# First full version of a fused cross-attention and top-2 expert FFN block in hand-synchronised Bass, with overlaid SBUF regions and a sorted-slot expert loop

A Trainium2 kernel in raw Bass, reviewed for correctness before it was run.

## The reference

~~~python
import numpy as np
import jax
import jax.numpy as jnp
def _softmax(x, axis=-1):
    return jax.nn.softmax(x, axis=axis)
def _gelu(x):
    return jax.nn.gelu(x, approximate=True)
def _silu(x):
    return jax.nn.silu(x)
def _sigmoid(x):
    return jax.nn.sigmoid(x)
def _layernorm(x, axis=-1, eps=1e-05):
    m = jnp.mean(x, axis=axis, keepdims=True)
    v = jnp.var(x, axis=axis, keepdims=True)
    return (x - m) / jnp.sqrt(v + eps)
def _scatter_add(tgt, idx, src, axis=0):
    return tgt.at[idx].add(src)
def _segment_sum(src, seg, n):
    return jax.ops.segment_sum(src, seg, n)
kernel_name = 'mk_xattn_ffn_d1_seqx_r4_265f0b'
def setup_inputs(seed: int=0):
    np.random.seed(seed)
    _w = jnp.asarray
    def _rec_inputs():
        import jax
        import jax.numpy as jnp
        _rk = jax.random.key(seed)
        x = 7.22e-05 + 1 * jax.random.normal(jax.random.fold_in(_rk, 1), (8, 112, 512), jnp.float32)
        _lenS = 112 - jax.random.randint(jax.random.fold_in(_rk, 7), (8,), 0, max(1, 112 // 4) + 1, jnp.int32)
        _lenS2 = 375 - jax.random.randint(jax.random.fold_in(_rk, 8), (8,), 0, max(1, 375 // 4) + 1, jnp.int32)
        _ctx_512P = jax.random.normal(jax.random.fold_in(_rk, 11), (8, 16, 128), jnp.float32)
        _ctx_512c = jax.random.dirichlet(jax.random.fold_in(_rk, 511), 0.3 * jnp.ones((16,), jnp.float32), (8, 375))
        _ctx_512t = jnp.einsum('bsk,bkd->bsd', _ctx_512c, _ctx_512P)
        _ctx_512t = _ctx_512t * jax.lax.rsqrt(jnp.mean(jnp.square(_ctx_512t)) + 1e-12) * 0.953939
        ctx_512 = -0.000514642 + 1.00011 * (_ctx_512t + 0.3 * jax.random.normal(jax.random.fold_in(_rk, 611), (8, 375, 128), jnp.float32))
        return (x, ctx_512)
    x, ctx_512 = _rec_inputs()
    def _L0_xattn_setup():
        import jax, jax.numpy as jnp
        import numpy as np
        B, S, H, NH, L = (2, 512, 512, 16, 128)
        HD = H // NH
        key = jax.random.key(seed)
        k1, k2, k3, k4, k5 = jax.random.split(key, 5)
        scale = 0.02
        return {'q': jax.random.normal(k1, (B, S, H), dtype=jnp.float32), 'latent_kv': jax.random.normal(k2, (B, S, L), dtype=jnp.float32), 'Wq': jax.random.normal(k3, (H, H), dtype=jnp.float32) * scale, 'Wkv_expand': jax.random.normal(k4, (2 * H, L), dtype=jnp.float32) * scale, 'Wout': jax.random.normal(k5, (H, H), dtype=jnp.float32) * scale}
    _L0_xattn_all = _L0_xattn_setup()
    _L0_xattn_in = {k: v for k, v in _L0_xattn_all.items() if k in ('Wq', 'Wkv_expand', 'Wout')}
    del _L0_xattn_all
    def _L0_ffn_setup():
        import jax, jax.numpy as jnp
        import numpy as np
        TOP_K = 2
        key = jax.random.key(seed)
        ks = jax.random.split(key, 6)
        B, S, H, F, E = (1, 512, 512, 352, 8)
        Fs = 2 * F
        std = jnp.float32(0.02)
        return {'hidden_states': jax.random.normal(ks[0], (B, S, H), jnp.float32), 'gate_weight': jax.random.normal(ks[1], (E, H), jnp.float32) * std, 'gate_up_weights': jax.random.normal(ks[2], (E, 2 * F, H), jnp.float32) * std, 'down_weights': jax.random.normal(ks[3], (E, H, F), jnp.float32) * std, 'shared_gate_up': jax.random.normal(ks[4], (2 * Fs, H), jnp.float32) * std, 'shared_down': jax.random.normal(ks[5], (H, Fs), jnp.float32) * std}
    _L0_ffn_all = _L0_ffn_setup()
    _L0_ffn_in = {k: v for k, v in _L0_ffn_all.items() if k in ('gate_weight', 'gate_up_weights', 'down_weights', 'shared_gate_up', 'shared_down')}
    del _L0_ffn_all
    return {'x': x, 'ctx_512': ctx_512, 'L0_xattn_Wq': _L0_xattn_in['Wq'], 'L0_xattn_Wkv_expand': _L0_xattn_in['Wkv_expand'], 'L0_xattn_Wout': _L0_xattn_in['Wout'], 'L0_ffn_gate_weight': _L0_ffn_in['gate_weight'], 'L0_ffn_gate_up_weights': _L0_ffn_in['gate_up_weights'], 'L0_ffn_down_weights': _L0_ffn_in['down_weights'], 'L0_ffn_shared_gate_up': _L0_ffn_in['shared_gate_up'], 'L0_ffn_shared_down': _L0_ffn_in['shared_down']}
def reference(x, ctx_512, L0_xattn_Wq, L0_xattn_Wkv_expand, L0_xattn_Wout, L0_ffn_gate_weight, L0_ffn_gate_up_weights, L0_ffn_down_weights, L0_ffn_shared_gate_up, L0_ffn_shared_down):
    import jax
    import jax.numpy as jnp
    def _L0_xattn_ref(q, latent_kv, Wq, Wkv_expand, Wout):
        import jax, jax.numpy as jnp
        import numpy as np
        B, S, H, NH, L = (2, 512, 512, 16, 128)
        HD = H // NH
        b, sq, _ = q.shape
        sk = latent_kv.shape[1]
        qp = q @ Wq.T
        kv = latent_kv @ Wkv_expand.T
        k, v = jnp.split(kv, 2, axis=-1)
        qh = qp.reshape(b, sq, NH, HD).transpose(0, 2, 1, 3)
        kh = k.reshape(b, sk, NH, HD).transpose(0, 2, 1, 3)
        vh = v.reshape(b, sk, NH, HD).transpose(0, 2, 1, 3)
        inv_sqrt_d = 1.0 / jnp.sqrt(jnp.float32(HD))
        scores = jnp.einsum('bhqd,bhkd->bhqk', qh, kh) * inv_sqrt_d
        causal = jnp.tril(jnp.ones((sq, sk), dtype=bool))
        scores = jnp.where(causal, scores, jnp.finfo(scores.dtype).min)
        attn = jax.nn.softmax(scores, axis=-1)
        out = jnp.einsum('bhqk,bhkd->bhqd', attn, vh)
        out = out.transpose(0, 2, 1, 3).reshape(b, sq, H)
        return out @ Wout.T
    def _L0_ffn_ref(hidden_states, gate_weight, gate_up_weights, down_weights, shared_gate_up, shared_down):
        import jax, jax.numpy as jnp
        import numpy as np
        TOP_K = 2
        B, S, H = hidden_states.shape
        E, twoF, _ = gate_up_weights.shape
        F = twoF // 2
        T = B * S
        x = hidden_states.reshape(T, H)
        logits = x @ gate_weight.T
        scores = jax.nn.softmax(logits, axis=-1)
        topk_w, topk_idx = jax.lax.top_k(scores, TOP_K)
        combine = jnp.zeros((T, E), x.dtype).at[jnp.arange(T)[:, None], topk_idx].add(topk_w)
        gu = jnp.einsum('th,efh->tef', x, gate_up_weights)
        act = jax.nn.silu(gu[..., :F]) * gu[..., F:]
        y = jnp.einsum('tef,te,ehf->th', act, combine, down_weights)
        Fs = shared_gate_up.shape[0] // 2
        sgu = x @ shared_gate_up.T
        sact = jax.nn.silu(sgu[:, :Fs]) * sgu[:, Fs:]
        y = y + sact @ shared_down.T
        return y.reshape(B, S, H)
    x = x + _L0_xattn_ref(_layernorm(x, axis=-1), ctx_512, L0_xattn_Wq, L0_xattn_Wkv_expand, L0_xattn_Wout)
    x = x + _L0_ffn_ref(_layernorm(x, axis=-1), L0_ffn_gate_weight, L0_ffn_gate_up_weights, L0_ffn_down_weights, L0_ffn_shared_gate_up, L0_ffn_shared_down)
    return x
_drawn_inputs = setup_inputs
def setup_inputs(seed=0):
    import zlib
    import numpy as np
    out = dict(_drawn_inputs(seed))
    spreads = {}
    factors = {'L0_xattn_Wq': 8.0,
     'L0_ffn_gate_weight': 5.505,
     'L0_ffn_gate_up_weights': 4.622,
     'L0_ffn_down_weights': 4.645,
     'L0_ffn_shared_gate_up': 3.661,
     'L0_ffn_shared_down': 3.662}
    for name, (base, spread) in spreads.items():
        noise = np.random.default_rng([zlib.crc32(name.encode()), seed]).standard_normal(out[name].shape)
        drawn = base * np.exp(spread * noise) if base else spread * noise
        out[name] = jnp.asarray(drawn.astype(out[name].dtype))
    for name, factor in factors.items():
        out[name] = (out[name] * factor).astype(out[name].dtype)
    return out
~~~

## The kernel

A first version; none has passed the check yet.

The kernel runs both layers in one launch. Eight batches of attention are software-pipelined over five engines, followed by the shared FFN in four token blocks. Routing builds one-hot picks and prefix counts on the PE, then scatters tokens into 21 expert-pure tiles of 128 rows. An expert loop reads its weights at a register offset. Because of the causal mask, only the first 112 context rows are loaded. SBUF is stretched by placing attention scratch, routing scratch and loop buffers inside regions that expert weights or other data occupy at other times.

~~~python
import numpy as np
import concourse.bass as bass
from concourse import mybir
from concourse.alu_op_type import AluOpType as ALU
ACT = mybir.ActivationFunctionType
F32 = mybir.dt.float32
U32 = mybir.dt.uint32
I32 = mybir.dt.int32
AX = mybir.AxisListType
P = 128
LN_EPS = 1e-5
MASKED = -3.0e38
class SbufMap:
    def __init__(self, nc):
        self.nc = nc
        self.at = -(-nc.sbuf_base // 32) * 32
    def region(self, nbytes):
        start, self.at = self.at, self.at + -(-nbytes // 32) * 32
        assert self.at <= self.nc.sbuf_usable_end, self.at
        return start
    def tensor(self, name, shape, dtype=F32):
        return self.inside([self.region(4 * int(np.prod(shape[1:]))), None], name, shape, dtype)
    def inside(self, cursor, name, shape, dtype=F32):
        nbytes = -(-4 * int(np.prod(shape[1:])) // 32) * 32
        t = self.nc.alloc_sbuf_tensor_at(name, shape, dtype, offset=cursor[0])
        cursor[0] += nbytes
        assert cursor[1] is None or cursor[0] <= cursor[1], name
        return t
def build(nc, x, ctxT, wqT, wkvT, woT, gateT, guT, dnT, sguT, sdnT, out):
    NB, SQ, H = x.shape
    L = ctxT.shape[0]
    C = H // P
    HD = 32
    NH = H // HD
    R = P // HD
    E = guT.shape[0]
    F = dnT.shape[1]
    FS = sdnT.shape[0]
    T = NB * SQ
    TOPK = 2
    NT = (TOPK * T + E * (P - 1)) // P
    FK = [(k, min(P, F - k)) for k in range(0, F, P)]
    FSK = [(k, min(P, FS - k)) for k in range(0, FS, P)]
    NQ = 4
    TQ = T // NQ
    BQ = NB // NQ
    SCALE = float(np.float32(1.0) / np.sqrt(np.float32(HD)))
    assert L == P and NT == 21 and NB == 8 and R == 4 and TQ == BQ * SQ
    m = SbufMap(nc)
    GU, DN = C * 2 * F, len(FK) * H
    w_exp_at = m.region(4 * E * (GU + DN))
    w_gu = nc.alloc_sbuf_tensor_at("w_gu", [P, E * GU], F32, offset=w_exp_at)
    w_dn = nc.alloc_sbuf_tensor_at("w_dn", [P, E * DN], F32, offset=w_exp_at + 4 * E * GU)
    w_shared_at = m.region(4 * (C * 2 * FS + len(FSK) * H))
    shared = [w_shared_at, m.at]
    w_sgu = m.inside(shared, "w_sgu", [P, C, 2 * FS])
    w_sdn = m.inside(shared, "w_sdn", [P, len(FSK), H])
    xres = m.tensor("xres", [SQ, NB, H])
    x2nT_at = m.region(4 * C * T)
    x2nT = nc.alloc_sbuf_tensor_at("x2nT", [P, C, T], F32, offset=x2nT_at)
    ident = m.tensor("ident", [P, P])
    w_gate = m.tensor("w_gate", [P, C, E])
    small = [m.at, nc.sbuf_usable_end]
    att = [w_exp_at + 4 * 2 * GU, w_exp_at + 4 * E * GU]
    w_q = m.inside(att, "w_q", [P, C, H])
    w_kv = m.inside(att, "w_kv", [P, 2 * H])
    w_o = m.inside(att, "w_o", [P, C, H])
    ctx_b = m.inside(att, "ctx_b", [P, SQ])
    mask = m.inside(att, "mask", [SQ, C, SQ])
    xn = m.inside(att, "xn", [SQ, H])
    xnT = m.inside(att, "xnT", [P, C, SQ])
    qT = m.inside(att, "qT", [P, C, SQ])
    kT = m.inside(att, "kT", [P, C, SQ])
    v_sb = m.inside(att, "v_sb", [SQ, H])
    score = [m.inside(att, f"score{r}", [SQ, C, SQ]) for r in range(R)]
    prob = [m.inside(att, f"prob{r}", [SQ, C, SQ]) for r in range(R)]
    probT = [m.inside(att, f"probT{r}", [SQ, C, SQ]) for r in range(R)]
    o_sb = m.inside(att, "o_sb", [SQ, H])
    oT = m.inside(att, "oT", [P, C, SQ])
    zeros = m.inside(att, "zeros", [P, H])
    keep = [w_exp_at + 4 * E * GU + 4 * 2 * DN, w_shared_at]
    x2n = m.inside(keep, "x2n", [SQ, H])
    x2n_all = m.inside(keep, "x2n_all", [SQ, NB, H])
    loop = [x2nT_at, x2nT_at + 4 * C * T]
    xsT = m.inside(loop, "xsT", [P, C, P])
    silu_e = m.inside(loop, "silu_e", [P, F])
    act_e = m.inside(loop, "act_e", [P, F])
    actT_e = m.inside(loop, "actT_e", [P, len(FK), P])
    y_sb = m.inside(loop, "y_sb", [P, H])
    gath = [w_shared_at, m.at]
    y_tok = m.inside(gath, "y_tok", [SQ, NB, TOPK, H])
    sb = lambda name, shape, dtype=F32: m.inside(small, name, shape, dtype)
    silu_s = [sb(f"silu_s{i}", [P, TQ]) for i in range(2)]
    actT_s = sb("actT_s", [P, len(FSK), TQ])
    xs_in = sb("xs_in", [P, H])
    negmax = sb("negmax", [SQ, R, C])
    rowsum = sb("rowsum", [SQ, NH])
    rrow = sb("rrow", [SQ, NH])
    bn1, mv1, var1, rstd1 = (sb(n, [SQ, k]) for n, k in (("bn1", 6), ("mv1", 2), ("var1", 1), ("rstd1", 1)))
    bn2, mv2, var2, rstd2 = (sb(n, [SQ, k]) for n, k in (("bn2", 6), ("mv2", 2), ("var2", 1), ("rstd2", 1)))
    minus_half = sb("minus_half", [SQ, 1])
    sb = lambda name, shape, dtype=F32: m.inside(keep, name, shape, dtype)
    tri = sb("tri", [SQ, SQ])
    ones = sb("ones", [SQ, P])
    down8 = sb("down8", [SQ, NB, E])
    below = sb("below", [P, E, E])
    thresh = sb("thresh", [P, E, T // P])
    tile_no = sb("tile_no", [1, NT, E])
    rt = lambda name: sb(name, [SQ, NB, E])
    logit, pexp, prb, eq, cand, oh1, oh2, prb2 = (rt(n) for n in "logit pexp prb eq cand oh1 oh2 prb2".split())
    rv = lambda name: sb(name, [SQ, NB])
    lmax, lsum, lrec, first1, first2 = (rv(n) for n in "lmax lsum lrec first1 first2".split())
    topw = m.inside(small, "topw", [SQ, TOPK, NB])
    picked = sb("picked", [SQ, NB + 1, E])
    before = sb("before", [SQ, NB + 1, E])
    count = sb("count", [P, E])
    over = sb("over", [P, E, T // P])
    tiles = sb("tiles", [P, E])
    tilesb = sb("tilesb", [P, E, E])
    base = sb("base", [P, E])
    slot = rt("slot")
    slot1 = rt("slot1")
    slot2 = rt("slot2")
    slot_i = m.inside(small, "slot_i", [SQ, TOPK, NB], U32)
    started = sb("started", [1, NT, E])
    eid_f = sb("eid_f", [1, NT])
    eid = m.inside(small, "eid", [1, NT], I32)
    bank = [nc.alloc_psum_tensor(f"bank{i}", [P, 512], F32) for i in range(8)]
    S = bank[0:4]
    A, B, CC, D = bank[4:8]
    xs_dram = nc.dram_tensor("xs_dram", [NT * P, H], F32, kind="Internal")
    ys_dram = nc.dram_tensor("ys_dram", [NT * P, H], F32, kind="Internal")
    names = ("const sel x0 xrest wq wkv wo wgate ctx zero zt sh we0 we1 wlate "
             "st1 rs1a rs1b ve1 xn T1 xnT Q QT K KT V Vs S ms mask exp PT PTa PTd O rr On OTp OT op x1 st2 bs2 bs1 rs2a rs2b "
             "ve2 x2n cp T2 x2T lg rt lexp tripe trip rank base pos scat sg ssil sact sdn sres "
             "rtc xin Tx xsT eg esil eact Ta aT edn ey yst gat fin out").split()
    s = {n: nc.alloc_semaphore(f"s_{n}") for n in names}
    s_gat = [nc.alloc_semaphore(f"s_gat{b}") for b in range(NB)]
    def chunked(b, n=H):
        return b[0:SQ, 0:n]
    with nc.Block() as block:
        @block.sync
        def _(sp):
            sp.dma_start(xres[:, 0, :], x[0]).then_inc(s["x0"], 16)
            sp.dma_start(ctx_b[:, :], ctxT[:, 0, 0:SQ]).then_inc(s["ctx"], 16)
            sp.dma_start(w_q[:, :, :], wqT.rearrange("(c p) d -> p c d", p=P)).then_inc(s["wq"], 16)
            sp.dma_start(w_kv[:, :], wkvT).then_inc(s["wkv"], 16)
            sp.dma_start(xres[:, 1:NB, :], x[1:NB].rearrange("b q d -> q b d")).then_inc(s["xrest"], 16)
            sp.dma_start(w_o[:, :, :], woT.rearrange("(c p) d -> p c d", p=P)).then_inc(s["wo"], 16)
            sp.dma_start(w_gate[:, :, :], gateT).then_inc(s["wgate"], 16)
            sp.wait_ge(s["zt"], 1)
            sp.dma_start(xs_dram[:, :].rearrange("(n p) d -> p n d", p=P),
                         zeros[:, :].unsqueeze(1).to_broadcast([P, NT, H])).then_inc(s["zero"], 16)
            sp.dma_start(w_sgu[:, :, :], sguT).then_inc(s["sh"], 16)
            whole = FS // P * P
            sp.dma_start(w_sdn[:, 0:whole // P, :],
                         sdnT[0:whole, :].rearrange("(k p) d -> p k d", p=P)).then_inc(s["sh"], 16)
            sp.dma_start(w_sdn[0:FS - whole, whole // P, :], sdnT[whole:FS, :]).then_inc(s["sh"], 16)
            def load_gu(e, sem):
                sp.dma_start(w_gu[:, e * GU:(e + 1) * GU], guT[e].rearrange("p c f -> p (c f)")).then_inc(sem, 16)
            def load_dn(e, sem):
                k2 = F // P * P
                at = w_dn[:, e * DN:(e + 1) * DN].rearrange("p (k d) -> p k d", d=H)
                sp.dma_start(at[:, 0:k2 // P, :],
                             dnT[e, 0:k2, :].rearrange("(k p) d -> p k d", p=P)).then_inc(sem, 16)
                sp.dma_start(at[0:F - k2, k2 // P, :], dnT[e, k2:F, :]).then_inc(sem, 16)
            with sp.Fori(1, NB) as b:
                sp.wait_ge(s["V"], b)
                sp.dma_start(ctx_b[:, :], ctxT[:, bass.ds(b, 1), 0:SQ]).then_inc(s["ctx"], 16)
            for e in range(2):
                load_gu(e, s["we0"])
                load_dn(e, s["we0"])
            sp.wait_ge(s["op"], NB)
            sp.wait_ge(s["zero"], 16)
            for e in range(2, E):
                load_gu(e, s["we0"])
            sp.wait_ge(s["pos"], 3)
            sp.wait_ge(s["scat"], 16 * TOPK * NB)
            for e in range(2, E):
                load_dn(e, s["we0"])
            def load_x(i):
                sp.dma_start(xs_in[:, :], xs_dram[bass.ds(i * P, P), :]).then_inc(s["xin"], 16)
            def store_y(i):
                sp.dma_start(ys_dram[bass.ds(i * P, P), :], y_sb[:, :]).then_inc(s["yst"], 16)
            load_x(0)
            sp.wait_ge(s["Tx"], 1)
            load_x(1)
            with sp.Fori(1, NT - 1) as i:
                sp.wait_ge(s["Tx"], i + 1)
                load_x(i + 1)
                sp.wait_ge(s["ey"], i)
                store_y(i - 1)
            for i in (NT - 2, NT - 1):
                sp.wait_ge(s["ey"], i + 1)
                store_y(i)
            for b in range(NB):
                sp.wait_ge(s["fin"], b + 1)
                sp.dma_start(out[b], xres[:, b, :]).then_inc(s["out"], 16)
            sp.wait_ge(s["out"], 16 * NB)
        @block.gpsimd
        def _(pool):
            cnt = [0]
            def own(ins):
                cnt[0] += 1
                ins.then_inc(s["sel"], 1)
                pool.wait_ge(s["sel"], cnt[0])
            own(pool.memset(ident[:, :], 0.0))
            pool.affine_select(out=ident[:, :], in_=ident[:, :], compare_op=ALU.not_equal, fill=1.0, base=0,
                               pattern=[[-1, P]], channel_multiplier=1).then_inc(s["const"], 1)
            pool.memset(minus_half[:, :], -0.5).then_inc(s["const"], 1)
            pool.memset(zeros[:, :], 0.0).then_inc(s["zt"], 1)
            own(pool.memset(mask[:, :, :], 0.0))
            pool.affine_select(out=mask[:, :, :], in_=mask[:, :, :], compare_op=ALU.is_ge, fill=MASKED, base=0,
                               pattern=[[0, C], [-1, SQ]], channel_multiplier=1).then_inc(s["const"], 1)
            pool.wait_ge(s["const"], 3)
            def rstd(n, stats, var, rs, mv, own_sem, done):
                pool.wait_ge(s[stats], n + 1)
                pool.tensor_scalar(var[:, :], mv[:, 1:2], LN_EPS, 1.0, ALU.add, ALU.mult).then_inc(s[own_sem], 1)
                pool.wait_ge(s[own_sem], n + 1)
                pool.tensor_tensor(rs[:, :], var[:, :], minus_half[:, :], ALU.pow).then_inc(s[done], 1)
            def rstd1_(n):
                rstd(n, "st1", var1, rstd1, mv1, "rs1a", "rs1b")
            def rstd2_(n):
                rstd(n, "st2", var2, rstd2, mv2, "rs2a", "rs2b")
                pool.wait_ge(s["x2n"], n + 1)
                pool.tensor_copy(x2n_all[:, bass.ds(n, 1), :], x2n[:, :].unsqueeze(1)).then_inc(s["cp"], 1)
            rstd1_(0)
            rstd1_(1)
            rstd1_(2)
            own(pool.memset(tri[:, :], 1.0))
            own(pool.affine_select(out=tri[:, :], in_=tri[:, :], compare_op=ALU.is_gt, fill=0.0, base=0,
                                   pattern=[[1, SQ]], channel_multiplier=-1))
            own(pool.memset(ones[:, :], 1.0))
            own(pool.iota(down8[:, :, :], [[0, NB], [-1, E]], base=E, channel_multiplier=0,
                          allow_small_or_imprecise_dtypes=True))
            own(pool.memset(below[:, :, :], 1.0))
            own(pool.affine_select(out=below[:, :, :], in_=below[:, :, :], compare_op=ALU.is_gt, fill=0.0, base=0,
                                   pattern=[[1, E], [-1, E]], channel_multiplier=0))
            own(pool.iota(thresh[:, :, :], [[0, E], [P, T // P]], base=0, channel_multiplier=0,
                          allow_small_or_imprecise_dtypes=True))
            own(pool.iota(tile_no[:, :, :], [[1, NT], [0, E]], base=0, channel_multiplier=0,
                          allow_small_or_imprecise_dtypes=True))
            pool.memset(before[:, 0:1, :], 0.0).then_inc(s["const"], 1)
            with pool.Fori(1, NB - 2) as b:
                rstd2_(b - 1)
                rstd1_(b + 2)
            for n in range(NB - 3, NB):
                rstd2_(n)
            pool.wait_ge(s["zero"], 16)
            pool.wait_ge(s["cp"], NB)
            pool.wait_ge(s["pos"], 2)
            for b in range(NB):
                for k in range(TOPK):
                    pool.indirect_dma_start(
                        out=xs_dram[:, :], out_offset=bass.IndirectOffsetOnAxis(ap=slot_i[:, k, b:b + 1], axis=0),
                        in_=x2n_all[:, b, :], in_offset=None).then_inc(s["scat"], 16)
            pool.wait_ge(s["yst"], 16 * NT)
            for b in range(NB):
                for k in range(TOPK):
                    pool.indirect_dma_start(
                        out=y_tok[:, b, k, :], out_offset=None, in_=ys_dram[:, :],
                        in_offset=bass.IndirectOffsetOnAxis(ap=slot_i[:, k, b:b + 1], axis=0)).then_inc(s_gat[b], 16)
        @block.tensor
        def _(pe):
            def transposes(dst, src, n=C):
                for c in range(n):
                    ins = pe.transpose(dst[:, c * SQ:(c + 1) * SQ], src[:, c * P:(c + 1) * P], ident[0:SQ, 0:SQ])
                return ins
            def t1(n):
                pe.wait_ge(s["xn"], n + 1)
                transposes(A, xn).then_inc(s["T1"], 1)
            def q_proj(n):
                pe.wait_ge(s["xnT"], n + 1)
                for j in range(C):
                    for c in range(C):
                        ins = pe.matmul(A[:, j * SQ:(j + 1) * SQ], w_q[:, c, j * P:(j + 1) * P], xnT[:, c, :],
                                        start=c == 0, stop=c == C - 1)
                ins.then_inc(s["Q"], 1)
            def k_proj(n):
                pe.wait_ge(s["ctx"], 16 * n + 16)
                for j in range(C):
                    ins = pe.matmul(CC[:, j * SQ:(j + 1) * SQ], w_kv[:, j * P:(j + 1) * P], ctx_b[:, :],
                                    start=True, stop=True)
                ins.then_inc(s["K"], 1)
            def v_proj(n):
                pe.matmul(B[0:SQ, :], ctx_b[:, :], w_kv[:, H:2 * H], start=True, stop=True).then_inc(s["V"], 1)
            def out_proj(n):
                pe.wait_ge(s["OT"], n + 1)
                for c in range(C):
                    ins = pe.matmul(B[0:SQ, :], oT[:, c, :], w_o[:, c, :], start=c == 0, stop=c == C - 1)
                ins.then_inc(s["op"], 1)
            def t2(n):
                pe.wait_ge(s["x2n"], n + 1)
                transposes(CC, x2n).then_inc(s["T2"], 1)
            def step(b, first=False, second=False, last=False):
                pe.wait_ge(s["QT"], b + 1)
                pe.wait_ge(s["KT"], b + 1)
                if not first:
                    pe.wait_ge(s["mask"], R * b)
                for c in range(C):
                    for r in range(R):
                        rows = slice(HD * r, HD * (r + 1))
                        ins = pe.matmul(S[r][0:SQ, c * SQ:(c + 1) * SQ], qT[rows, c, :], kT[rows, c, :],
                                        start=True, stop=True)
                        if c == C - 1:
                            ins.then_inc(s["S"], 1)
                if not first:
                    pe.wait_ge(s["OT"], b)
                if not last:
                    t1(b + 1)
                if not first:
                    pe.wait_ge(s["Vs"], b + 1)
                    if second:
                        pe.wait_ge(s["wo"], 16)
                    out_proj(b - 1)
                if not last:
                    q_proj(b + 1)
                if not first and not second:
                    pe.wait_ge(s["x2T"], b - 1)
                if not last:
                    k_proj(b + 1)
                for r in range(R):
                    pe.wait_ge(s["exp"], R * b + r + 1)
                    if r == 0 and not last:
                        pe.wait_ge(s["QT"], b + 2)
                    if r == 1 and not last:
                        pe.wait_ge(s["KT"], b + 2)
                    if r == 2:
                        pe.wait_ge(s["PTa"], 2 * b + 1)
                    if r == 3:
                        pe.wait_ge(s["PTd"], 2 * b + 1)
                    for c in range(C):
                        ins = pe.transpose((A, CC)[r % 2][0:SQ, c * SQ:(c + 1) * SQ], prob[r][:, c, :],
                                           ident[0:SQ, 0:SQ])
                    ins.then_inc(s["PT"], 1)
                pe.wait_ge(s["PTa"], 2 * b + 2)
                pe.wait_ge(s["PTd"], 2 * b + 2)
                pe.wait_ge(s["Vs"], b + 1)
                for h in range(NH):
                    cols = slice(h * HD, (h + 1) * HD)
                    ins = pe.matmul(D[0:SQ, cols], probT[h % R][:, h // R, :], v_sb[:, cols], start=True, stop=True)
                ins.then_inc(s["O"], 1)
                if not last:
                    if not first:
                        pe.wait_ge(s["x1"], b)
                    v_proj(b + 1)
                pe.wait_ge(s["On"], b + 1)
                transposes(A, o_sb).then_inc(s["OTp"], 1)
                if not first:
                    t2(b - 1)
            pe.wait_ge(s["const"], 3)
            t1(0)
            pe.wait_ge(s["wq"], 16)
            q_proj(0)
            pe.wait_ge(s["wkv"], 16)
            k_proj(0)
            v_proj(0)
            step(0, first=True)
            step(1, second=True)
            with pe.Fori(2, NB - 1) as b:
                step(b)
            step(NB - 1, last=True)
            pe.wait_ge(s["x1"], NB - 1)
            out_proj(NB - 1)
            def shared_block(q):
                for j, (k, w) in enumerate(FSK):
                    n = len(FSK) * q + j
                    G, U = S[j % 2], S[2 + j % 2]
                    if j >= 2:
                        pe.wait_ge(s["sact"], n - 1)
                    for dst, f0 in ((G, k), (U, FS + k)):
                        for c in range(C):
                            ins = pe.matmul(dst[0:w, 0:TQ], w_sgu[:, c, f0:f0 + w], x2nT[:, c, bass.ds(q * TQ, TQ)],
                                            start=c == 0, stop=c == C - 1)
                    ins.then_inc(s["sg"], 1)
                for t in range(BQ):
                    dst = (A, D)[t]
                    for j, (k, w) in enumerate(FSK):
                        if t == 0:
                            pe.wait_ge(s["sact"], len(FSK) * q + j + 1)
                        ins = pe.matmul(dst[0:SQ, :], actT_s[0:w, j, t * SQ:(t + 1) * SQ], w_sdn[0:w, j, :],
                                        start=j == 0, stop=j == len(FSK) - 1)
                    ins.then_inc(s["sdn"], 1)
            pe.wait_ge(s["sh"], 48)
            pe.wait_ge(s["mask"], R * NB)
            pe.wait_ge(s["x2T"], BQ)
            shared_block(0)
            t2(NB - 1)
            pe.wait_ge(s["x2T"], NB)
            pe.wait_ge(s["wgate"], 16)
            for b in range(NB):
                for c in range(C):
                    ins = pe.matmul(B[0:SQ, b * E:(b + 1) * E], x2nT[:, c, b * SQ:(b + 1) * SQ], w_gate[:, c, :],
                                    start=c == 0, stop=c == C - 1)
            ins.then_inc(s["lg"], 1)
            pe.wait_ge(s["sres"], BQ)
            shared_block(1)
            pe.wait_ge(s["trip"], 1)
            pe.matmul(B[0:SQ, 0:NB * E], tri[:, :], picked[:, 0:NB, :], start=True, stop=False)
            pe.matmul(B[0:SQ, 0:NB * E], ones[:, 0:SQ], before[:, 0:NB, :], start=False, stop=True).then_inc(s["rank"], 1)
            pe.matmul(CC[:, 0:E], ones[:, :], before[:, NB, :], start=True, stop=True).then_inc(s["rank"], 1)
            with pe.Fori(2, NQ) as q:
                pe.wait_ge(s["sres"], BQ * q)
                shared_block(q)
            def gate_up(i):
                pe.wait_ge(s["xsT"], i + 1)
                e = pe.value_load(eid[0:1, bass.ds(i, 1)], min_val=0, max_val=E - 1)
                for dst, f0 in ((S[0], 0), (S[1], F)):
                    for c in range(C):
                        ins = pe.matmul(dst[:, 0:F], xsT[:, c, :], w_gu[:, bass.ds(e * GU + (c * 2 * F + f0), F)],
                                        start=c == 0, stop=c == C - 1)
                    ins.then_inc(s["eg"], 1)
            def t_x(i):
                pe.wait_ge(s["xin"], 16 * i + 16)
                for c in range(C):
                    ins = pe.transpose(S[2][:, c * P:(c + 1) * P], xs_in[:, c * P:(c + 1) * P], ident[:, :])
                ins.then_inc(s["Tx"], 1)
            def down(i):
                pe.wait_ge(s["aT"], i + 1)
                e = pe.value_load(eid[0:1, bass.ds(i, 1)], min_val=0, max_val=E - 1)
                for j, (k, w) in enumerate(FK):
                    ins = pe.matmul(A[:, :], actT_e[0:w, j, :], w_dn[0:w, bass.ds(e * DN + j * H, H)],
                                    start=j == 0, stop=j == len(FK) - 1)
                ins.then_inc(s["edn"], 1)
            def t_act(i):
                pe.wait_ge(s["eact"], i + 1)
                for j, (k, w) in enumerate(FK):
                    ins = pe.transpose(S[3][0:w, j * P:(j + 1) * P], act_e[:, k:k + w], ident[:, :])
                ins.then_inc(s["Ta"], 1)
            pe.wait_ge(s["sres"], NB)
            t_x(0)
            pe.wait_ge(s["pos"], 3)
            pe.wait_ge(s["we0"], 16 * 3 * E)
            gate_up(0)
            t_x(1)
            t_act(0)
            gate_up(1)
            t_x(2)
            down(0)
            t_act(1)
            with pe.Fori(2, NT - 1) as i:
                gate_up(i)
                t_x(i + 1)
                pe.wait_ge(s["ey"], i - 1)
                down(i - 1)
                t_act(i)
            gate_up(NT - 1)
            pe.wait_ge(s["ey"], NT - 2)
            down(NT - 2)
            t_act(NT - 1)
            pe.wait_ge(s["ey"], NT - 1)
            down(NT - 1)
        @block.scalar
        def _(act):
            def copy_out(dst, src, sem):
                act.activation(dst, src, ACT.Copy).then_inc(s[sem], 1)
            def as_chunks(b, w=SQ, p=P):
                return b[0:p, 0:C * w].rearrange("p (c q) -> p c q", c=C)
            def put_xnT(n):
                act.wait_ge(s["T1"], n + 1)
                copy_out(xnT[:, :, :], as_chunks(A), "xnT")
            def put_qT(n):
                act.wait_ge(s["Q"], n + 1)
                copy_out(qT[:, :, :], as_chunks(A), "QT")
            def put_v(n):
                act.wait_ge(s["V"], n + 1)
                copy_out(v_sb[:, :], B[0:SQ, :], "Vs")
            def put_x2T(n):
                act.wait_ge(s["T2"], n + 1)
                copy_out(x2nT[:, :, bass.ds(n * SQ, SQ)], as_chunks(CC), "x2T")
            def exps(b, r):
                act.wait_ge(s["mask"], R * b + r + 1)
                for c in range(C):
                    h = R * c + r
                    ins = act.activation(prob[r][:, c, :], score[r][:, c, :], ACT.Exp, bias=negmax[:, r, c:c + 1],
                                         accum_out=rowsum[:, h:h + 1])
                ins.then_inc(s["exp"], 1)
            def put_pT(b, r):
                act.wait_ge(s["PT"], R * b + r + 1)
                copy_out(probT[r][:, :, :], as_chunks(A, p=SQ), "PTa")
            def step(b, first=False, last=False):
                if not last:
                    put_xnT(b + 1)
                exps(b, 0)
                exps(b, 1)
                if not last:
                    put_qT(b + 1)
                exps(b, 2)
                exps(b, 3)
                put_pT(b, 0)
                put_pT(b, 2)
                if not last:
                    put_v(b + 1)
                act.wait_ge(s["OTp"], b + 1)
                copy_out(oT[:, :, :], as_chunks(A), "OT")
                if not first:
                    put_x2T(b - 1)
            put_xnT(0)
            put_qT(0)
            put_v(0)
            step(0, first=True)
            with act.Fori(1, NB - 1) as b:
                step(b)
            step(NB - 1, last=True)
            def shared_silu(q):
                for j, (k, w) in enumerate(FSK):
                    act.wait_ge(s["sg"], len(FSK) * q + j + 1)
                    act.activation(silu_s[j % 2][0:w, :], S[j % 2][0:w, 0:TQ], ACT.Silu).then_inc(s["ssil"], 1)
            shared_silu(0)
            put_x2T(NB - 1)
            act.wait_ge(s["rt"], 1)
            act.activation(pexp[:, :, :], logit[:, :, :], ACT.Exp).then_inc(s["lexp"], 1)
            shared_silu(1)
            with act.Fori(2, NQ) as q:
                shared_silu(q)
            def put_xsT(i):
                act.wait_ge(s["Tx"], i + 1)
                copy_out(xsT[:, :, :], as_chunks(S[2], w=P), "xsT")
            def silu(i):
                act.wait_ge(s["eg"], 2 * i + 1)
                act.activation(silu_e[:, :], S[0][:, 0:F], ACT.Silu).then_inc(s["esil"], 1)
            def put_y(i, wait=True):
                act.wait_ge(s["edn"], i + 1)
                if wait:
                    act.wait_ge(s["yst"], 16 * i)
                copy_out(y_sb[:, :], A[:, :], "ey")
            act.wait_ge(s["sdn"], NB)
            put_xsT(0)
            silu(0)
            put_xsT(1)
            silu(1)
            put_xsT(2)
            put_y(0, wait=False)
            with act.Fori(2, NT - 1) as i:
                silu(i)
                put_xsT(i + 1)
                put_y(i - 1)
            silu(NT - 1)
            put_y(NT - 2)
            put_y(NT - 1)
        @block.vector
        def _(dve):
            def stats(n, bn, mv, own_sem, done):
                dve.bn_stats(bn[:, :], xres[:, bass.ds(n, 1), :].rearrange("q b d -> q (b d)")).then_inc(s[own_sem], 1)
                dve.wait_ge(s[own_sem], n + 1)
                dve.bn_aggr(mv[:, :], bn[:, :]).then_inc(s[done], 1)
            def apply(n, dst, mv, rs, ready, done):
                dve.wait_ge(s[ready], n + 1)
                dve.tensor_scalar(dst[:, :], xres[:, bass.ds(n, 1), :].rearrange("q b d -> q (b d)"),
                                  mv[:, 0:1], rs[:, 0:1], ALU.subtract, ALU.mult).then_inc(s[done], 1)
            def norm1(n):
                stats(n, bn1, mv1, "bs1", "st1")
                apply(n, xn, mv1, rstd1, "rs1b", "xn")
            def put_kT(n):
                dve.wait_ge(s["K"], n + 1)
                dve.tensor_copy(kT[:, :, :], CC[:, 0:C * SQ].rearrange("p (c q) -> p c q", c=C)).then_inc(s["KT"], 1)
            def add_attention(n):
                dve.wait_ge(s["op"], n + 1)
                at = xres[:, bass.ds(n, 1), :].rearrange("q b d -> q (b d)")
                dve.tensor_tensor(at, at, B[0:SQ, :], ALU.add).then_inc(s["x1"], 1)
                dve.wait_ge(s["x1"], n + 1)
            def put_pT(b, r):
                dve.wait_ge(s["PT"], R * b + r + 1)
                dve.tensor_copy(probT[r][:, :, :], CC[0:SQ, 0:C * SQ].rearrange("p (c q) -> p c q", c=C))\
                   .then_inc(s["PTd"], 1)
            def step(b, first=False, second=False, ahead=2):
                for r in range(R):
                    dve.wait_ge(s["S"], R * b + r + 1)
                    dve.scalar_tensor_tensor(out=score[r][:, :, :].rearrange("p c k -> p (c k)"),
                                             in0=S[r][0:SQ, 0:C * SQ], scalar=SCALE,
                                             in1=mask[:, :, :].rearrange("p c k -> p (c k)"),
                                             op0=ALU.mult, op1=ALU.add).then_inc(s["ms"], 1)
                    dve.wait_ge(s["ms"], R * b + r + 1)
                    dve.tensor_reduce(negmax[:, r, :], score[r][:, :, :], AX.X, ALU.max, negate=True)\
                       .then_inc(s["mask"], 1)
                if not first:
                    add_attention(b - 1)
                    stats(b - 1, bn2, mv2, "bs2", "st2")
                if ahead >= 1:
                    put_kT(b + 1)
                put_pT(b, 1)
                put_pT(b, 3)
                if not first:
                    if not second:
                        dve.wait_ge(s["cp"], b - 1)
                    apply(b - 1, x2n, mv2, rstd2, "rs2b", "x2n")
                dve.wait_ge(s["exp"], R * b + R)
                dve.reciprocal(rrow[:, :], rowsum[:, :]).then_inc(s["rr"], 1)
                dve.wait_ge(s["rr"], b + 1)
                dve.wait_ge(s["O"], b + 1)
                dve.tensor_tensor(o_sb[:, :].rearrange("q (h d) -> q h d", d=HD),
                                  D[0:SQ, :].rearrange("q (h d) -> q h d", d=HD),
                                  rrow[:, :].unsqueeze(2).to_broadcast([SQ, NH, HD]), ALU.mult).then_inc(s["On"], 1)
                if ahead >= 2:
                    norm1(b + 2)
            dve.wait_ge(s["x0"], 16)
            norm1(0)
            put_kT(0)
            dve.wait_ge(s["xrest"], 16)
            dve.wait_ge(s["T1"], 1)
            norm1(1)
            dve.wait_ge(s["const"], 3)
            step(0, first=True)
            step(1, second=True)
            with dve.Fori(2, NB - 2) as b:
                step(b)
            step(NB - 2, ahead=1)
            step(NB - 1, ahead=0)
            add_attention(NB - 1)
            stats(NB - 1, bn2, mv2, "bs2", "st2")
            dve.wait_ge(s["cp"], NB - 1)
            apply(NB - 1, x2n, mv2, rstd2, "rs2b", "x2n")
            def shared_act(q):
                for j, (k, w) in enumerate(FSK):
                    dve.wait_ge(s["ssil"], len(FSK) * q + j + 1)
                    dve.tensor_tensor(actT_s[0:w, j, :], S[2 + j % 2][0:w, 0:TQ], silu_s[j % 2][0:w, :], ALU.mult)\
                       .then_inc(s["sact"], 1)
                for t in range(BQ):
                    dve.wait_ge(s["sdn"], BQ * q + t + 1)
                    at = xres[:, bass.ds(q * BQ + t, 1), :].rearrange("q b d -> q (b d)")
                    dve.tensor_tensor(at, at, (A, D)[t][0:SQ, :], ALU.add).then_inc(s["sres"], 1)
            cnt = [0]
            def link(ins):
                cnt[0] += 1
                ins.then_inc(s["rtc"], 1)
                dve.wait_ge(s["rtc"], cnt[0])
            def over_e(v):
                return v.unsqueeze(2).to_broadcast([SQ, NB, E])
            def pick(p, top, first, oh):
                link(dve.tensor_reduce(top, p[:, :, :], AX.X, ALU.max))
                link(dve.tensor_tensor(eq[:, :, :], p[:, :, :], over_e(top), ALU.is_equal))
                link(dve.tensor_tensor(cand[:, :, :], eq[:, :, :], down8[:, :, :], ALU.mult))
                link(dve.tensor_reduce(first[:, :], cand[:, :, :], AX.X, ALU.max))
                link(dve.tensor_tensor(oh[:, :, :], down8[:, :, :], over_e(first[:, :]), ALU.is_equal))
            shared_act(0)
            dve.wait_ge(s["lg"], 1)
            dve.wait_ge(s["const"], 4)
            lg = B[0:SQ, 0:NB * E].rearrange("p (b e) -> p b e", e=E)
            link(dve.tensor_reduce(lmax[:, :], lg, AX.X, ALU.max))
            dve.tensor_tensor(logit[:, :, :], lg, over_e(lmax[:, :]), ALU.subtract).then_inc(s["rt"], 1)
            dve.wait_ge(s["lexp"], 1)
            link(dve.tensor_reduce(lsum[:, :], pexp[:, :, :], AX.X, ALU.add))
            link(dve.reciprocal(lrec[:, :], lsum[:, :]))
            link(dve.tensor_tensor(prb[:, :, :], pexp[:, :, :], over_e(lrec[:, :]), ALU.mult))
            pick(prb, topw[:, 0, :], first1, oh1)
            link(dve.scalar_tensor_tensor(out=prb2[:, :, :], in0=oh1[:, :, :], scalar=-2.0, in1=prb[:, :, :],
                                          op0=ALU.mult, op1=ALU.add))
            pick(prb2, topw[:, 1, :], first2, oh2)
            link(dve.tensor_tensor(picked[:, 0:NB, :], oh1[:, :, :], oh2[:, :, :], ALU.add))
            for b in range(NB):
                last = dve.tensor_tensor(before[:, b + 1, :], before[:, b, :], picked[:, b, :], ALU.add)
                if b < NB - 1:
                    link(last)
            last.then_inc(s["trip"], 1)
            shared_act(1)
            dve.wait_ge(s["rank"], 2)
            link(dve.tensor_copy(count[:, :], CC[:, 0:E]))
            link(dve.tensor_tensor(over[:, :, :], count[:, :].unsqueeze(2).to_broadcast([P, E, T // P]),
                                   thresh[:, :, :], ALU.is_gt))
            link(dve.tensor_reduce(tiles[:, :], over[:, :, :], AX.X, ALU.add))
            link(dve.tensor_tensor(tilesb[:, :, :], tiles[:, :].unsqueeze(1).to_broadcast([P, E, E]),
                                   below[:, :, :], ALU.mult))
            link(dve.tensor_reduce(base[:, :], tilesb[:, :, :], AX.X, ALU.add))
            link(dve.scalar_tensor_tensor(out=slot[:, :, :], in0=base[0:SQ, :].unsqueeze(1).to_broadcast([SQ, NB, E]),
                                          scalar=float(P), in1=B[0:SQ, 0:NB * E].rearrange("p (b e) -> p b e", e=E),
                                          op0=ALU.mult, op1=ALU.add))
            link(dve.tensor_tensor(slot1[:, :, :], slot[:, :, :], oh1[:, :, :], ALU.mult))
            link(dve.tensor_tensor(slot2[:, :, :], slot[:, :, :], oh2[:, :, :], ALU.mult))
            with nc.allow_low_precision(reason="slots are whole numbers under 2^24, exact in both types"):
                dve.tensor_reduce(slot_i[:, 0, :], slot1[:, :, :], AX.X, ALU.add).then_inc(s["pos"], 1)
                dve.tensor_reduce(slot_i[:, 1, :], slot2[:, :, :], AX.X, ALU.add).then_inc(s["pos"], 1)
            link(dve.tensor_tensor(started[:, :, :], tile_no[:, :, :], base[0:1, :].unsqueeze(1).to_broadcast([1, NT, E]),
                                   ALU.is_ge))
            link(dve.tensor_reduce(eid_f[:, :], started[:, :, :], AX.X, ALU.add))
            dve.tensor_scalar(eid[:, :], eid_f[:, :], -1.0, None, ALU.add).then_inc(s["pos"], 1)
            with dve.Fori(2, NQ) as q:
                shared_act(q)
            def expert_act(i):
                dve.wait_ge(s["esil"], i + 1)
                dve.wait_ge(s["eg"], 2 * i + 2)
                dve.tensor_tensor(act_e[:, :], S[1][:, 0:F], silu_e[:, :], ALU.mult).then_inc(s["eact"], 1)
                dve.wait_ge(s["Ta"], i + 1)
                whole, rest = F // P, F % P
                dve.tensor_copy(actT_e[:, 0:whole, :], S[3][:, 0:whole * P].rearrange("p (k t) -> p k t", k=whole))
                dve.tensor_copy(actT_e[0:rest, whole, :], S[3][0:rest, whole * P:(whole + 1) * P]).then_inc(s["aT"], 1)
            expert_act(0)
            with dve.Fori(1, NT) as i:
                expert_act(i)
            for b in range(NB):
                dve.wait_ge(s_gat[b], 16 * TOPK)
                link(dve.scalar_tensor_tensor(out=xres[:, b, :], in0=y_tok[:, b, 0, :], scalar=topw[:, 0, b:b + 1],
                                              in1=xres[:, b, :], op0=ALU.mult, op1=ALU.add))
                dve.scalar_tensor_tensor(out=xres[:, b, :], in0=y_tok[:, b, 1, :], scalar=topw[:, 1, b:b + 1],
                                         in1=xres[:, b, :], op0=ALU.mult, op1=ALU.add).then_inc(s["fin"], 1)
def kernel(x, ctx_512, L0_xattn_Wq, L0_xattn_Wkv_expand, L0_xattn_Wout, L0_ffn_gate_weight,
           L0_ffn_gate_up_weights, L0_ffn_down_weights, L0_ffn_shared_gate_up, L0_ffn_shared_down):
    import concourse.bacc as bacc
    from concourse.bass_utils import run_bass_kernel_spmd
    def by_rows(w):
        t = np.swapaxes(np.asarray(w), -1, -2)
        t = t.reshape(*t.shape[:-2], t.shape[-2] // P, P, t.shape[-1])
        return np.swapaxes(t, -3, -2)
    arrays = {
        "x": x,
        "ctxT": np.asarray(ctx_512).transpose(2, 0, 1),
        "wqT": np.asarray(L0_xattn_Wq).T,
        "wkvT": np.asarray(L0_xattn_Wkv_expand).T,
        "woT": np.asarray(L0_xattn_Wout).T,
        "gateT": by_rows(L0_ffn_gate_weight),
        "guT": by_rows(L0_ffn_gate_up_weights),
        "dnT": np.swapaxes(np.asarray(L0_ffn_down_weights), 1, 2),
        "sguT": by_rows(L0_ffn_shared_gate_up),
        "sdnT": np.asarray(L0_ffn_shared_down).T,
    }
    arrays = {n: np.ascontiguousarray(a) for n, a in arrays.items()}
    nc = bacc.Bacc("TRN2", target_bir_lowering=False, num_devices=1, dynamic_dma_scratch_size=8192)
    args = [nc.dram_tensor(n, a.shape, F32, kind="ExternalInput").ap() for n, a in arrays.items()]
    out = nc.dram_tensor("out", x.shape, F32, kind="ExternalOutput").ap()
    build(nc, *args, out)
    result = run_bass_kernel_spmd(nc, [arrays], core_ids=[0])
    return result.results[0]["out"]
~~~

## The check

The check is the build for the chip, then a run in the instruction-level simulator with its race detector on. The run must end, and the outputs must be finite and agree with the reference within bounds. The ways it can end:

A. it passes
B. a data race: two accesses to the same memory (SBUF, PSUM or DRAM) that nothing orders, a PSUM bank conflict among them
C. a semaphore race: a wait that different increments can meet, or an increment or clear that is not ordered with a wait and can change what the wait sees
D. deadlock or hang: instructions wait on each other for ever, whether the build finds the cycle, the simulator stops, or the run times out
E. NaN or inf turns up in an output or on the way
F. wrong values: finite, but they differ from the reference by more than the check allows
G. a read of memory that was never written or still holds another tile's data, or an access out of bounds
H. the build refuses the kernel: no space, an operand or instruction that the hardware rules do not allow, or a check of the builder such as low-precision accumulation
I. the chip stops the program with an error

## The review, before the run

**SBUF overlays, the highest risk.**
- `att` holds 59,584 of 67,584 bytes. `keep` holds about 25.7 KB of 36,864, `loop` 8,448 of 14,336, and `y_tok` 32,768 of 34,816. The map ends near 215 KB above its base, which fits with the scratch cut to 8 KiB.
- Experts 2–7 of `w_gu` land on `att` after `sp.wait_ge(s["op"], NB)` and `zero`. `op`=8 follows OT, OTp, On, O, PTa/PTd, exp and mask, so every attention reader is finished.
- Experts 2–7 of `w_dn` land on `keep` after `pos`≥3 and `scat`≥256. That covers `x2n` (t2 precedes lg), `tri`/`ones`/`before` (through rank) and `x2n_all` (scatter completion).
- `xsT`, `act_e` and `y_sb` replace `x2nT` after `act.wait_ge(s["sdn"], NB)`; DVE inherits that order through `esil`. `y_tok` replaces the shared weights after `yst`≥336.

**PSUM banks.**
- A: t1 waits OT≥b, q_proj waits xnT, PT r=0 waits QT≥b+2, r=2 waits PTa≥2b+1, and the o_sb transpose follows PTa≥2b+2.
- B: out_proj(b-1) waits Vs≥b+1, and v_proj(b+1) waits x1≥b. The gate logits come after x2n≥8, hence after x1=8.
- CC: k_proj(b+1) waits x2T≥b-1 from step 2 onward; step 0 runs no t2, so step 1 needs no such wait. t2(7) is ordered after put_x2T(6) because sact depends on ssil, which ACT issues later.
- D is held by On. S is held by mask≥4b, then by `sact`≥n-1; six chunks per block preserve bank parity.
- Expert loop: S[0] is covered because put_xsT(i) follows silu(i-1). S[1] is covered by t_act(i-1) waiting eact, S[2] by xsT, S[3] by aT, and A by ey.
- Several finished groups share a bank. The Trainium skill's PSUM page says a first matmul clears bits, not data, so they survive.

**Counts and cycles.**
- `we0` receives 24 DMAs, 384 in all, and is waited only at 16·3·E=384. `sh` is 48, `scat` 256, and each `s_gat` 32, all waited at their totals.
- `ctx`, `xin` and `yst` are waited partially, but each next DMA starts only after its predecessor was consumed.
- The trips agree: pool runs rstd1 for 0–2 then 3–7, and rstd2 for 0–4 then 5–7. DVE runs steps 0, 1, 2–5, 6, 7. PE and ACT each cover eight steps, and the expert loop covers 21 tiles on SP, PE, ACT and DVE.
- SP loads tile i+1 before it waits `ey`≥i, so the store and load chain has no cycle. t_x(0) precedes the `we0` wait.
- DVE reaches `trip` before shared_act(1), and ACT runs the routing exp before shared_silu(1).

**Same-engine reads after writes.** Routing uses `link`. bn_stats, the score reduction and `rrow` each wait on their own semaphore, and `add_attention` waits x1.

**Indices and values.**
- The head map 4c+r agrees in q, k, prob, rowsum and v. `tri` is a strict prefix. Ceilings use seven thresholds, enough for 896 rows.
- At most 21 tiles are needed: 2808/128=21.9, floored. `eid` takes the last started expert, so empty experts are harmless.
- Padding rows are zeroed before the scatter. Partial last chunks (96 and 64 rows) are never read past their end.
- -3e38 stays finite and exp gives 0. Top-k ties resolve to the lowest index. Router weights are not renormalised, as in the reference.

**Doubtful places.**
- Score matmuls take operands at `rows = slice(HD * r, ...)`, including partition 96. The Trainium skill's TensorE page allows row tiles at 0/32/64/96, and each row tile has its own bank. A stricter builder could object.
- `picked[:, 0:NB, :]` is a 3-D moving operand into a 2-D output, and one ctx DMA has an extra unit dimension. Element counts agree.
- Least trusted: sixteen indirect scatters into `xs_dram[:, :]` in flight together. Slots are unique, so rows are disjoint, but a detector using the whole access pattern would see overlap.

A 0.64, B 0.09, C 0.03, D 0.04, E 0.02, F 0.04, G 0.02, H 0.11, I 0.01
Forecast: A.

## The result

The version passed the check.

## Why

The only run shown is this one, and it passed. The ordering below is read from the code, and every "slip" is reasoning, not run.

**SBUF overlays.** Experts 2 to 7 of `w_gu` land on the attention scratch. The load sits behind `sp.wait_ge(s["op"], NB)` and `sp.wait_ge(s["zero"], 16)`. The second wait covers `zeros`, the source of the fill DMA, which lies in that scratch.

Experts 2 to 7 of `w_dn` land on the routing scratch, behind `pos`≥3 and `sp.wait_ge(s["scat"], 16 * TOPK * NB)`, which is 256. Without the `scat` wait, a load could overwrite `x2n_all` while scatters still read it. `topw`, `slot_i` and `eid` are needed later, and the code puts them in `small`, outside that region.

**Padding rows.** The pool waits `zero`≥16 before the scatters. Without an order between the two, the fill of `xs_dram` could erase scattered rows or be reported as a DRAM race.

**Order on the pool.** Each loop trip runs `rstd2_(b - 1)` and then `rstd1_(b + 2)`. DVE's `step(b)` likewise runs `stats(b - 1, ...)` and `apply(b - 1, ...)` before `norm1(b + 2)`. With the two pool calls swapped, the pool would wait on `st1`, which DVE raises later in its step. DVE would stand earlier, at `apply`, waiting on `rs2b`, which the pool raises only after that wait. That is a deadlock.

**Expert loop on SP.** In trip i, `load_x(i + 1)` comes before `sp.wait_ge(s["ey"], i)`. On PE, `t_x(i + 1)` comes before `down(i - 1)`, and ACT's `put_y(i - 1)` needs that `down`. With SP's two steps swapped, SP would hold at `ey`, and the load that PE needs would stand behind that wait.

**Expert buffers.**
- `gate_up(i)` rewrites S[0] and S[1] after `t_act(i - 1)`, which waited `eact`.
- `t_x(i + 1)` rewrites S[2] after `gate_up(i)` waited `xsT`.
- `t_act(i)` rewrites S[3] after `down(i - 1)` waited `aT`.
- `down(i - 1)` rewrites A after `pe.wait_ge(s["ey"], i - 1)`.
- `put_y` waits `yst`≥16·i, so one store at a time uses `y_sb`, and the partial waits on `yst` are unambiguous.

**Bank CC.** `k_proj(b + 1)` waits `x2T`≥b-1, the copy of the transpose made in the previous step. `t2(NB - 1)` has no such wait next to it. Its order comes from `shared_block(0)`, whose `sact` waits need `ssil`. ACT raises `ssil` only after `put_x2T(NB - 2)`. Moving `t2(NB - 1)` ahead of that block would lose this edge.

**Single-buffered `x2n`.** In steps 2 to 7, `apply(b - 1)` follows `dve.wait_ge(s["cp"], b - 1)` for the pool's copy. For PE's transpose it relies on `S` of step b, which PE issues after `t2(b - 2)`. The final `apply` relies on `op`≥8 in the same way.

**Numbers.** Query rows stop at 111, so the causal mask never reaches a key past 111, and loading 112 context rows is enough. At most floor(2808/128) = 21 tiles are needed, which is `NT`. No expert holds more than 896 tokens, so seven thresholds give the ceiling. Subtracting 2 from the first pick keeps it out of the second, since probabilities do not exceed 1. `MASKED` is finite, and its exponential is 0.

**Not settled.** The pass gives no error margin, so closeness to the bounds is unknown. It shows that sixteen scatters in flight on `xs_dram` were accepted, but not whether the detector compares rows or trusts the indirect form. It also does not show how near the routing came to a tie.

## On a chip

A simulator pass leaves open whether the chip's Exp and Silu stay close enough. The Trainium skill's ScalarE page gives Exp an error budget of 400 ULP, and `pick` turns those values into a discrete choice of experts, so a near tie could route a token differently. No chip run is shown.

## The review in hindsight

The forecast was right. What decided it was following each overlay to the wait that frees it, and counting trips per engine. The best step was the indirect edge for CC: "t2(7) is ordered after put_x2T(6) because sact depends on ssil, which ACT issues later." A search for a wait next to `t2` would have reported a missing one.

Two places were less closed than they could have been. The review listed operands at partition 96 as a doubtful place, although it had itself cited a rule allowing that start.

It also passed over the step-to-step reuse of some single-buffered tensors, such as `x2n` and `silu_e`. They hold, but, apart from the direct `cp` wait for the pool's copy of `x2n`, only through chains across engines: `S` and PE's order for `x2n`, and `t_act` waiting `eact` before the next `gate_up` for `silu_e`. In `expert_act` the first of two copies into `actT_e` carries no increment, so PE's `aT` wait covers it only through DVE's order. The review did not name that dependence.

The doubt about the scatters was fair, since nothing in the code shows how the detector treats them.

## What to carry to other kernels

When scratch is laid inside regions that later hold weights, list every tensor in the region and find the wait that retires its last reader, including DMAs that read it as a source. In hand-synchronised pipelines, write out the order of waits on each engine for one steady trip and compare neighbours, because two swapped lines can close a cycle. A missing adjacent wait is not yet a race: follow the chain through the other engines, and note it, since moving a call can break it.
